# A change to a kernel

A Trainium2 kernel in raw Bass. Each change is traced through the code before it is run; then its result is given, and at the end why.

## The inputs

From the reference program:

~~~python
kernel_name = 'mk_gnn_resnorm_d4_gnn_r16_df1ee5'
~~~

The reference program's inputs, by name, type and shape:

~~~text
x: float32 [6250, 128]
src: int32 [106250]
dst: int32 [106250]
edge_attr_128: float32 [106250, 128]
edge_attr_3: float32 [106250, 3]
L0_gnn_W: float32 [128, 128]
L0_gnn_attn_l: float32 [128]
L0_gnn_attn_r: float32 [128]
L1_gnn_global_feat: float32 [1, 128]
L1_gnn_W_c: float32 [384, 128]
L1_gnn_b_c: float32 [128]
L1_gnn_W1: float32 [128, 128]
L1_gnn_b1: float32 [128]
L1_gnn_W2: float32 [128, 128]
L1_gnn_b2: float32 [128]
L1_gnn_W3: float32 [128, 128]
L1_gnn_b3: float32 [128]
L2_gnn_W1: float32 [128, 128]
L2_gnn_as1: float32 [128]
L2_gnn_ad1: float32 [128]
L2_gnn_We1: float32 [3, 128]
L2_gnn_ae1: float32 [128]
L2_gnn_b1: float32 [128]
L2_gnn_g1: float32 [128]
L2_gnn_be1: float32 [128]
L2_gnn_W2: float32 [128, 128]
L2_gnn_as2: float32 [128]
L2_gnn_ad2: float32 [128]
L2_gnn_We2: float32 [3, 128]
L2_gnn_ae2: float32 [128]
L2_gnn_b2: float32 [128]
L2_gnn_g2: float32 [128]
L2_gnn_be2: float32 [128]
L2_gnn_W3: float32 [128, 128]
L2_gnn_as3: float32 [128]
L2_gnn_ad3: float32 [128]
L2_gnn_We3: float32 [3, 128]
L2_gnn_ae3: float32 [128]
L2_gnn_b3: float32 [128]
L2_gnn_g3: float32 [128]
L2_gnn_be3: float32 [128]
L3_gnn_W1: float32 [5, 128, 128]
L3_gnn_b1: float32 [5, 128]
L3_gnn_W2: float32 [5, 128, 128]
L3_gnn_b2: float32 [5, 128]
L3_gnn_bn1_g: float32 [5, 128]
L3_gnn_bn1_b: float32 [5, 128]
L3_gnn_bn2_g: float32 [5, 128]
L3_gnn_bn2_b: float32 [5, 128]
L3_gnn_bn3_g: float32 [5, 128]
L3_gnn_bn3_b: float32 [5, 128]
~~~

## The kernel

This version passes the check below. Parts that the changes do not touch are left out, as marked.

~~~python
from contextlib import ExitStack
import concourse.bass as bass
from concourse import mybir
F32 = mybir.dt.float32
BF16 = mybir.dt.bfloat16
F16 = mybir.dt.float16
F32R = mybir.dt.float32r
I32 = mybir.dt.int32
ALU = mybir.AluOpType
ACT = mybir.ActivationFunctionType
AX = mybir.AxisListType
P = 128
N = 6250
E = 106250
D = 128
NB = -(-N // P)
GB = 5
NBP = -(-NB // (2 * GB)) * 2 * GB
NP = NBP * P
W = 4
TE = W * P
T = -(-E // TE)
TP = T + 1
U = 16
NG = 8
RT = 16
# ... lines 27 to 30 left out
K = -(-(T + NB - 1) // U) * U
KJ = -(-K // P)
KP = KJ * P
KW = KP * W
# ... lines 35 to 38 left out
PE_LAG, DVE_LAG, ACT_LAG = 7, 8, 6
# ... lines 40 to 43 left out
FIRST = 14
EARLY = 86
STORED = T // 2
RUN = 16
NV = -(-(W * T) // RUN)
NH = 3
PAIR = 2
C = D + 4
DEN, FS, MAX, ER = 0, 1, D + 1, D + 2
R = D + 1
RC = D + 2
# ... lines 55 to 61 left out
ET = W * T
DUMP = NB * P
BINS = NB + 1
HT = ET // 2
# ... lines 66 to 68 left out
RG = 4
# ... lines 70 to 74 left out
AT = -(-E // P)
# ... lines 76 to 88 left out
GROUPS = -(-NB // GS)
XE = 3
X0 = 2 * GROUPS - 2
assert X0 + -(-NB // XE) + 2 < NB
PAD_DST = NBP * P
L2VECS = ("b", "g", "be")
GVECS = ("b1", "b2", "bn1_g", "bn1_b", "bn2_g", "bn2_b", "bn3_g", "bn3_b")
def build(nc, a, out):
    ctx = ExitStack()
    with ctx:
        pe, dve, act, pool, sp = nc.tensor, nc.vector, nc.scalar, nc.gpsimd, nc.sync
        def sb(name, cols, dt=F32, parts=P):
# ... lines 101 to 107 stand in the diff
        mask_rows = dram("mask_rows", (KP + NG, P, TE), BF16)
        tail_rows = dram("tail_rows", (L1U * P, D))
        gat_rows = dram("gat_rows", (NP, RC))
        gathered = dram("gathered_0", (T // PAIR, P, PAIR * W * RC))
        sums_t = dram("sums_t", (P, NP))
        by_src = dram("by_src", (ET * P, RC))
        counts = dram("counts", ((NB + 1) * P * NWIN, WD), F16)
        adj = counts.rearrange("(i p w) c -> i p (w c)", p=P, w=NWIN)
        of_steps = dram("of_steps", (2, P, AK))
        step_rows = dram("step_rows", (2, AK), I32)
        joint = dram("joint", (1, 1))
        joint_at = dram("joint_at", (1, 1), I32)
        sorted_ids = dram("sorted_ids", (ET, 2 * P))
        X = sb("x_nodes", NBP * D)
        XTa = sb("xT_a", NP)
        XTb = sb("xT_b", NP)
        ident = sb("ident", P)
# ... lines 125 to 129 left out
        vec = sb("vectors", 128)
        aff = sb("affine", 2)
# ... lines 132 to 135 left out
        rows5 = [sb(f"rows5_{h}", GB * D) for h in range(2)]
        Wcur = sb("w_cur", D + 2)
# ... lines 138 to 140 left out
        er0 = sb("er_0", NBP)
# ... lines 142 to 145 left out
        S = gsb("state", NBP * C)
# ... lines 147 to 151 left out
        src_cols = gsb("src_cols", ET)
        dst_cols = gsb("dst_cols", ET)
        Wext = gsb("w_ext", 4 * (D + 2))
        src_idx = gsb("src_idx", ET, I32)
        extra = gsb("extra_counts", NV * NBP, F16)
        staging = gsb("gat_stage", 2 * GB * RC)
        gst = [staging[:, h * GB * RC:(h + 1) * GB * RC] for h in range(2)]
        al_cols = gsb("al_cols", 4 * KW + AHEAD * W)
        ring = gsb("ring", RT * W * RC)
# ... lines 161 to 172 left out
        PS = ctx.enter_context(nc.psum_tensor("ps", [P, 8 * 512], F32))
# ... lines 174 to 198 left out
        def end_phase(pool_dmas=()):
            for name, count in pool_dmas:
                pool.wait_ge(q[name], count)
            if pool_dmas:
                pool.dma_reset(sem_range)
            nc.all_engine_barrier(sems_to_clear=sem_range)
        def settled(eng):
            eng.sem_inc(q["open"], 1)
        class Serial:
            def __init__(self):
                self.counts = {"chain": 0, "load2": 0}
                self.last = ()
            def wait(self, eng):
                for name in self.last:
                    eng.wait_ge(q[name], self.counts[name])
            def together(self, *steps):
                for eng in {id(eng): eng for eng, *_ in steps}.values():
                    self.wait(eng)
                after = set()
                for eng, ins, *inc in steps:
                    name = "load2" if eng is pool and inc else "chain"
                    ins().then_inc(q[name], *(inc or [1]))
                    self.counts[name] += (inc or [1])[0]
                    after.add(name)
                self.last = tuple(sorted(after))
            def __call__(self, *step):
                self.together(step)
        def xb(t, c=D):
            return t[:, :].rearrange("p (b c) -> p b c", c=c)
        Xb, Sb = xb(X), xb(S, C)
        Sf = Sb[:, :, FS:FS + D]
        row = lambda v: v.rearrange("(a n) -> a n", a=1)
        col = lambda v: v.rearrange("(n a) -> n a", a=1)
        VB = {}
        def vcol(name):
            if name not in VB:
# ... lines 235 to 240 stand in the diff
                                           fill=1.0, base=0, pattern=[[-1, P]], channel_multiplier=1))
        s(pool, lambda: pool.iota(iota_p[:, :], pattern=[[0, 1]], base=0, channel_multiplier=1,
                                  allow_small_or_imprecise_dtypes=True))
# ... lines 244 to 283 stand in the diff
            load(Wst[:, i * D:(i + 1) * D], w)
        load(vcol("gf"), a["L1_gnn_global_feat"].rearrange("a n -> n a"))
        for v in ("b_c", "b1", "b2", "b3"):
            load(vcol("L1" + v), col(a["L1_gnn_" + v]))
        for l in range(3):
            for v in L2VECS:
                load(vcol(f"L2{v}{l}"), col(a[f"L2_gnn_{v}{l + 1}"]))
        g0 = len(VB)
        for l in range(GIN):
            for v in GVECS:
# ... lines 294 to 337 stand in the diff
        DVE_ROWS = [(SLOT, AHEAD), (BC, 1), (BC, -DVE_LAG)]
        ACT_ROWS = [(BC, 0), (NEED, AHEAD)]
        change = XTb[0:1, 3072:3072 + KP]
        s = Serial()
        s(pool, lambda: pool.iota(kcol, pattern=[[P, KJ]], base=0, channel_multiplier=1,
# ... lines 343 to 348 stand in the diff
        s(dve, lambda: dve.tensor_copy(XTb[0:1, 3072:3072 + T], firsts))
        s(dve, lambda: dve.tensor_tensor(start_row[:, 0:T], start_row[:, 0:T], XTb[0:1, 3072:3072 + T], ALU.add))
        s(dve, lambda: dve.memset(start_row[:, T:TP], float(T + NB - 1)))
        for o in range(0, TP, 512):
            n = min(512, TP - o)
            s(pe, lambda: pe.matmul(PS[:, o:o + n], ones[0:1, :], start_row[:, o:o + n], start=True, stop=True))
        s.together(*[(dve, lambda j=j: dve.tensor_scalar(XTb[:, 4096 + j * 512:4096 + j * 512 + TP], PS[:, 0:TP],
                                                         kcol[:, j:j + 1], 0.0, ALU.is_le, ALU.add,
                                                         accum_out=tcol[:, j:j + 1])) for j in range(KJ)])
# ... lines 358 to 375 stand in the diff
        s(dve, lambda: dve.tensor_copy(dlocB, dlocR))
# ... lines 377 to 395 stand in the diff
        s(dve, lambda: dve.tensor_scalar(tabR[:, 2 * KJ:3 * KJ], tcol, float(T - 1), 1.0, ALU.min, ALU.add))
        s(dve, lambda: dve.tensor_copy(tI, tcol))
        s(dve, lambda: dve.tensor_scalar(tI, tI, RT - 1, None, ALU.bitwise_and))
        s(dve, lambda: dve.tensor_copy(tabR[:, KJ:2 * KJ], tI))
        s(dve, lambda: dve.tensor_scalar(tabR[:, KJ:2 * KJ], tabR[:, KJ:2 * KJ], float(W * RC), None, ALU.mult))
        s(pe, lambda: pe.transpose(PS[0:3 * KJ, 0:P], tabR, ident[:, :]))
        s(dve, lambda: dve.tensor_copy(rows5[0][0:3 * KJ, 0:P].bitcast(I32), PS[0:3 * KJ, 0:P]))
        steptab = XTb[0:1, 0:3 * KP].bitcast(I32)
        s.together(*[(sp, lambda r=r, o=r * KP: sp.dma_start(
            steptab[:, o:o + KP].rearrange("a (j p) -> a j p", p=P),
            rows5[0][r * KJ:(r + 1) * KJ, 0:P].bitcast(I32)), 16) for r in range(3)])
        rowtab = lambda r, o, n=K: steptab[:, r * KP + o:r * KP + o + n]
        of_row = lambda t, c, i: t[:, :].rearrange("a (k c) -> a k c", c=c)[:, :, i]
        s.together((dve, lambda: dve.memset(act_tab[:, :], 0)), (dve, lambda: dve.memset(dve_tab[:, :], 0)),
                   (dve, lambda: dve.memset(pe_tab[:, :], 0)))
        s(dve, lambda: dve.memset(of_row(act_tab, 2, 1), T))
        s.together(*[(dve, lambda t=t, c=c, i=i, r=r, lead=lead: dve.tensor_copy(
            of_row(t, c, i)[:, PAD - lead:PAD - lead + K], rowtab(r, 0)))
            for t, c, wanted in ((act_tab, 2, ACT_ROWS), (dve_tab, 4, DVE_ROWS), (pe_tab, 1, PE_ROWS)) for i, (r, lead) in enumerate(wanted)])
        s(dve, lambda: dve.memset(change, 0.0))
        s(dve, lambda: dve.tensor_tensor(change[:, 0:K - 1], rowtab(BC, 1, K - 1), rowtab(BC, 0, K - 1), ALU.subtract))
        s(dve, lambda: dve.tensor_scalar(change, change, MASKED / C, None, ALU.mult))
# ... lines 418 to 423 stand in the diff
        for l in range(3):
            w0 = VB[f"We{l}0"]
            s(pe, lambda: pe.matmul(PS[:, 3 * l:3 * l + 3], vcol(f"ae{l}").to_broadcast([P, P]),
# ... lines 427 to 449 stand in the diff
            hits = [XTa[:, i * size:(i + 1) * size] for i in range(15)] + \
                [XTb[:, i * size:(i + 1) * size] for i in range(15)] + \
                [ring[:, i * size:(i + 1) * size] for i in range(20)]
            hit = [v.bitcast(BF16) for v in hits]
            assert len(hit) >= BINS
            block = al_cols[:, 0:HT].bitcast(BF16)
            strip = al_cols[:, 416:512].bitcast(BF16)
            earlier = al_cols[:, 512:576].bitcast(BF16)
            choose = al_cols[:, 576:608].bitcast(F16)
            below, lower = al_cols[:, 640:768], al_cols[:, 768:896]
            count, cum = S[:, ET:2 * ET], S[:, 5 * KW:5 * KW + ET]
# ... lines 461 to 466 left out
            def constants():
# ... lines 468 to 473 left out
                s.wait(pe)
                s.wait(dve)
            def count_bins():
# ... lines 477 to 483 left out
                m.then_inc(q["product"], 1)
# ... lines 485 to 492 left out
            def bin_starts():
                dve.wait_ge(q["product"], 1)
# ... lines 495 to 505 left out
            def rank_bins():
                s.wait(pe)
                for b in range(BINS):
                    if b >= 4:
                        pe.wait_ge(q["summed"], b - 3)
                    for h in range(2):
                        to = PS[:, b % 4 * 1024 + h * 512:b % 4 * 1024 + h * 512 + HT]
# ... lines 513 to 532 left out
        def edge_scores(s):
            def to_cols(src, dst):
                s.together(*[(pe, lambda i=i: pe.transpose(PS[:, 2048 + i * P:2048 + (i + 1) * P],
                                                           src[:, i * P:(i + 1) * P], ident[:, :]))
                             for i in range(KJ * W)])
                s(dve, lambda: dve.tensor_copy(dst.rearrange("p (j k w) -> p j w k", j=KJ, w=W),
                                               PS[:, 2048:2048 + KW].rearrange("p (j w k) -> p j w k", j=KJ, w=W)))
# ... lines 540 to 549 left out
        def extra_counts(s):
# ... lines 551 to 569 left out
            def make(v):
                if v == 0:
                    s.wait(act)
                if v >= 8:
                    act.wait_ge(q["product"], v - 7)
# ... lines 575 to 579 left out
            for r in range(NV):
                for i in range(masks_before(r), masks_before(r + 1)):
                    make_masks(i)
                dve.wait_ge(q["product"], (r + 1) * RUN)
                dve.tensor_copy(extra[:, r * NBP:(r + 1) * NBP], PS[:, r % 4 * 512:r % 4 * 512 + NBP]
                                ).then_inc(q["evac"], 1)
            for v in range(ET):
# ... lines 587 to 590 left out
                pe.matmul(PS[:, r % 4 * 512:r % 4 * 512 + NBP], one[v % 8][:, 0:P], one[v % 8][:, P:size],
                          start=v % RUN == 0, stop=v % RUN == RUN - 1).then_inc(q["product"], 1)
# ... lines 593 to 595 left out
        def masks_before(r):
            groups = ET // L1U
            return 0 if r == 0 else min(NMADE, LATE - BEGIN + (r - 1) * RUN * (groups - LATE) // ET)
        def load_numbers(i):
            b = i % MADE
            if i >= MADE:
                sp.wait_ge(q[f"st{b}"], 16 * (i // MADE))
            sp.dma_start(made[b].rearrange("p (s e) -> p s e", e=TE),
                         dloc_rows[i * MS:(i + 1) * MS, :].rearrange("(a s) e -> a s e", a=1)
                         .to_broadcast([P, MS, TE])).then_inc(q[f"dl{b}"], 16)
# ... lines 606 to 609 left out
        def store_masks(i):
            b = i % MADE
            sp.wait_ge(q["m_ready"], i + 1)
            sp.dma_start(mask_rows[i * MS:(i + 1) * MS, :, :].rearrange("s p e -> p s e"),
                         made[b].rearrange("p (s e) -> p s e", e=TE)).then_inc(q[f"st{b}"], 16)
        def sort_rows():
# ... lines 616 to 622 left out
            for g in range(n):
# ... lines 624 to 628 left out
                src = rows_of[g * L1U * P:(g + 1) * L1U * P, :] if g < n - 1 else tail_rows
                for eng in (sp, act):
                    if g >= RG:
                        eng.wait_ge(q[f"rows{b}"], 16 * L1U * (g // RG))
                sp.dma_start(buf(b)[:, :, 0:D], tiled(src)).then_inc(q[f"ld{b}"], 16)
# ... lines 634 to 637 left out
                for o, t in ((D, src_cols), (D + 1, dst_cols)):
                    act.activation(buf(b)[:, :, o], t[:, g * L1U:(g + 1) * L1U], ACT.Copy).then_inc(q["stage"], 1)
# ... lines 640 to 643 left out
                pool.wait_ge(q["stage"], 2 * (g + 1))
# ... lines 645 to 650 left out
            for b in range(MADE):
                sp.wait_ge(q[f"st{b}"], 16 * len(range(b, NMADE, MADE)))
# ... lines 653 to 718 left out
        def adjacency_steps():
# ... lines 720 to 785 left out
            full = AT // P
# ... lines 787 to 812 left out
            s.wait(sp)
# ... lines 814 to 820 left out
        def turn():
            with pe.Fori(0, HALF) as it:
                for h in range(2):
                    pe.wait_ge(q["stage"], it * 2 + h + 1)
                    pe.wait_ge(q["evac"], it * 2 + h + 1)
                    for u in range(GB):
                        pe.transpose(PS[:, h * 1024 + u * D:h * 1024 + (u + 1) * D],
                                     rows5[h][:, u * D:(u + 1) * D], ident[:, :]).then_inc(q["mm"], 1)
        def node_to_feature(t, c, dst):
            src = group_src(t, c)
            pe.sem_inc(q["mm"], 2 * GB)
            dve.sem_inc(q["evac"], 2)
            with act.Fori(0, HALF) as it:
                for h in range(2):
                    act.wait_ge(q["mm"], it * (2 * GB) + (h + 1) * GB)
                    act.activation(rows5[h][:, :].rearrange("p (b c) -> p b c", c=D), src(it * 2 + h),
                                   ACT.Copy).then_inc(q["stage"], 1)
            turn()
            with dve.Fori(0, HALF) as it:
                for h in range(2):
                    dve.wait_ge(q["mm"], it * (2 * GB) + (h + 3) * GB)
                    dve.tensor_copy(dst[:, bass.ds((it * 2 + h) * (GB * P), GB * P)],
                                    PS[:, h * 1024:h * 1024 + GB * P]).then_inc(q["evac"], 1)
            end_phase()
        def feature_to_node(src, t, c, func, scale, shift):
            pe.sem_inc(q["mm"], 2 * GB)
            dve.sem_inc(q["evac"], 2)
            with act.Fori(0, HALF) as it:
                for h in range(2):
                    act.wait_ge(q["mm"], it * (2 * GB) + (h + 1) * GB)
                    act.activation(rows5[h][:, :], src[:, bass.ds((it * 2 + h) * (GB * P), GB * P)],
                                   func, bias=shift, scale=scale).then_inc(q["stage"], 1)
            turn()
            with dve.Fori(0, HALF) as it:
                for h in range(2):
                    dve.wait_ge(q["mm"], it * (2 * GB) + (h + 3) * GB)
# ... lines 857 to 860 left out
        def linear(src, w, dst, bias, func=None, scale=None, shift=None, second=None, norm=None):
            if func is not None:
                with act.Fori(0, NCH // 2) as it:
                    for h in range(2):
                        act.wait_ge(q["mm"], it * 2 + h + 1)
                        act.activation(rows5[h][:, 0:CH], src[:, bass.ds((it * 2 + h) * CH, CH)], func,
                                       bias=shift, scale=scale).then_inc(q["stage"], 1)
# ... lines 868 to 927 left out
        def conv_out(bias, gamma, beta):
# ... lines 929 to 936 left out
            def stage(it, h):
                dve.wait_ge(q["mm"], it * (2 * GB) + (h + 1) * GB)
                settled(dve)
                dve.tensor_tensor(rows5[h][:, :].rearrange("p (b c) -> p b c", c=D), group_src(S, C)(it * 2 + h),
                                  w[:, bass.ds((it * 2 + h) * GB, GB)].rearrange("p (b a) -> p b a", a=1)
                                  .to_broadcast([P, GB, D]), ALU.mult).then_inc(q["stage"], 1)
# ... lines 943 to 967 left out
        def layer_norm():
            st = XTa[:, 0:6 * NBP]
# ... lines 970 to 1013 left out
        def project(keep):
            if keep:
                dve.memset(Sb[:, :, DEN], 1.0).then_inc(q["memset"], 1)
            W2 = D + 2
# ... lines 1018 to 1022 left out
            def stage(g, h):
                act.wait_ge(q["mm"], g + 1)
                act.activation(rows5[h][:, :], XTa[:, bass.ds(g * (GB * P), GB * P)],
                               ACT.Identity, bias=aff[:, 1:2], scale=aff[:, 0:1]).then_inc(q["stage"], 1)
            def rows_out(it, h):
                act.wait_ge(q["mm"], it * 2 + h + 3)
                act.wait_ge(q[f"st{h}"], it * 16 + 16)
                for b0, n in ((0, 3), (3, GB - 3)):
                    v = PS[:, h * 1024 + b0 // 3 * 512:h * 1024 + b0 // 3 * 512 + n * W2]
                    act.activation(gst[h][:, b0 * RC:(b0 + n) * RC].rearrange("p (b c) -> p b c", c=RC)[:, :, 1:RC],
                                   v.rearrange("p (b c) -> p b c", c=W2)[:, :, 0:R], ACT.Copy
                                   ).then_inc(q["out"], 1)
# ... lines 1035 to 1053 left out
            with dve.Fori(0, HALF) as it:
                for h in range(2):
                    dve.wait_ge(q["out"], (it * 2 + h) * 2 + 6)
                    for b0, n in ((0, 3), (3, GB - 3)):
                        o = h * 1024 + b0 // 3 * 512
                        v = PS[:, o:o + n * W2].rearrange("p (b c) -> p b c", c=W2)
                        st = S[:, bass.ds((it * 2 + h) * (GB * C) + b0 * C, n * C)] \
                            .rearrange("p (b c) -> p b c", c=C)
                        if keep:
                            dve.tensor_copy(st[:, :, FS:FS + D], v[:, :, 0:D])
                            dve.tensor_scalar(st[:, :, MAX:MAX + 1], v[:, :, D:D + 1], cur[:, 3:4], None, ALU.add)
                            to = st[:, :, ER:ER + 1]
                        else:
                            to = er0[:, b0:][:, bass.ds((it * 2 + h) * GB, n)].rearrange("p (b a) -> p b a", a=1)
                        last = dve.tensor_copy(to, v[:, :, D + 1:D + 2])
# ... lines 1069 to 1082 left out
        def counts_of(eng, regs):
            to = count_regs[eng.engine][0:len(regs)]
# ... lines 1085 to 1127 left out
        def gather_first_layer(begin, end):
            first, pairs = begin // PAIR, (end - begin) // PAIR
# ... lines 1130 to 1144 left out
            def load(it, g):
                sp.dma_start(ring[:, g * W * RC:(g + 1) * W * RC],
                             gathered[bass.ds(it * (RT // PAIR // 2) + g // PAIR // 2, 1), :,
                                      g % PAIR * W * RC:(g % PAIR + 1) * W * RC].rearrange("a p c -> (a p) c")
                             ).then_inc(q[f"rows{g}"], 16)
# ... lines 1150 to 1190 left out
        NODE, COL, BLOCK = range(3, 6)
        LIMIT = {BC: (0, NB * C), SLOT: (0, (RT - 1) * W * RC), NEED: (1, T), NODE: (0, NB * P), COL: (0, ET - W),
                 BLOCK: (FS, NB * C + FS)}
        def pipeline(eng, body, lag, table, rows, every, first=None, U=U, K=K):
# ... lines 1195 to 1220 left out
        def gat_edges(al0, streamed=False, turn=None):
# ... lines 1222 to 1280 left out
            def pe_body(n, u, have, look):
# ... lines 1282 to 1289 left out
                if have(7):
# ... lines 1291 to 1297 left out
                    m.then_inc(q["product"], 1)
# ... lines 1299 to 1317 left out
            def dve_body(n, u, have, look):
                m = sm[u % 8]
                if have(0):
# ... lines 1321 to 1325 left out
                    dve.tensor_tensor_reduce(out=m[:, 0:TE], in0=spread(u)[:, 0:TE],
                                             in1=mask[g], scale=1.0,
                                             scalar=m[:, TE + 1:TE + 2], op0=ALU.add, op1=ALU.min,
                                             accum_out=m[:, TE:TE + 1]).then_inc(q["masked"], 1)
                if have(8):
                    v = (u - 8) % U
                    st = S[:, bass.ds(look(BC, -DVE_LAG), R)]
                    dve.wait_ge(q["product"], n - 7)
# ... lines 1334 to 1354 left out
            def act_body(n, u, have, look):
# ... lines 1356 to 1367 left out
                if have(6):
                    v = (u - 6) % U
                    act.wait_ge(q["transposed"], n - 5)
                    if have(10):
                        act.wait_ge(q["product"], n - 9)
                    act.activation(pw[v % 4], bank(BP + v % 2, TE), ACT.Copy).then_inc(q["pw_ready"], 1)
# ... lines 1374 to 1396 left out
            if not streamed:
                for i in range(2 * STREAMS):
                    act.wait_ge(q[f"st{i}"], 16 * K // 2)
# ... lines 1400 to 1402 left out
        def source_sums():
            dve.memset(S[:, :], 0.0).then_inc(q["memset"], 1)
# ... lines 1405 to 1412 left out
            def load(g, h, done=None):
                if done is not None:
                    sp.wait_ge(q["product"], done)
                    sp.wait_ge(q["stage"], g * 2 - 6)
                sp.dma_start(ring[:, h * group:(h + 1) * group].rearrange("p (t c) -> p t c", c=RC),
                             by_src[bass.ds(g * (RG * TE), RG * TE), :].rearrange("(t p) c -> p t c", p=P)
                             ).then_inc(q[f"ld{h}"], 16)
            for h in range(RG):
                load(h, h)
            loads, pairs = T // RG, (EARLY - FIRST) // PAIR
# ... lines 1423 to 1431 left out
            with act.Fori(0, T // RT) as it:
                for h in range(RG):
                    act.wait_ge(q[f"ld{h}"], it * 16 + 16)
                    v = ring[:, h * group:(h + 1) * group].rearrange("p (t c) -> p t c", c=RC)
                    for o, to in ((D, src_cols), (D + 1, dst_cols)):
                        act.activation(to[:, bass.ds((it * RG + h) * (RG * W), RG * W)], v[:, :, o], ACT.Copy
                                       ).then_inc(q["stage"], 1)
            def pe_body(n, u, have, look):
# ... lines 1440 to 1445 left out
                m.then_inc(q["product"], 1)
            def dve_body(n, u, have, look):
                if have(0):
                    dve.wait_ge(q["stage"], look(NEED, 0))
                    if have(4):
                        dve.wait_ge(q["product"], n - 3)
# ... lines 1452 to 1456 left out
                if have(2):
                    v = (u - 2) % SU
                    st = S[:, bass.ds(look(BLOCK, -2), D)]
                    dve.wait_ge(q["product"], n - 1)
                    if have(3):
                        dve.wait_ge(q["summed"], n - 2)
                    dve.tensor_tensor(st, st, bank(v % 4, D), ALU.add).then_inc(q["summed"], 1)
# ... lines 1464 to 1467 left out
        def second_layer(l, following):
# ... lines 1469 to 1476 left out
            def rectify(w):
                if w >= 2:
                    act.wait_ge(q["mm"], w - 1)
                act.activation(rows5[w % 2][:, 0:width_of(w)], XTa[:, w * WD:w * WD + width_of(w)], ACT.Relu,
                               bias=aff[:, 1:2], scale=aff[:, 0:1]).then_inc(q["stage"], 1)
# ... lines 1482 to 1493 left out
            def pe_program():
                for w in range(NWIN):
                    pe.wait_ge(q["stage"], w + 1)
# ... lines 1497 to 1501 left out
            def dve_program():
                for w in range(NWIN):
                    dve.wait_ge(q["mm"], w + 1)
                    settled(dve)
                    dve.bn_stats(stat[:, w * 6:w * 6 + 6], bank(w % 4, min(WD, N - w * WD))).then_inc(q["stats"], 1)
# ... lines 1507 to 1514 left out
        def aggregate(l, first):
# ... lines 1516 to 1525 left out
            def sp_program():
                sp.dma_start(wst(7), a["L3_gnn_W2"][bass.ds(l, 1), :, :].rearrange("a i o -> (a i) o")
                             ).then_inc(q["load"], 16)
                for n in range(2 * NB):
                    k, i = divmod(n, NB)
                    before = n - len(part0) if k == 0 else n - len(part1) if i >= len(part1) else NB - 1
                    if n == NB:
                        sp.wait_ge(q["stage"], GROUPS)
# ... lines 1534 to 1536 left out
                    c0, c1 = edges[k]
                    sp.dma_start(tile_at(n), adj[i, :, c0:c1]).then_inc(q[sem_at(n)], 16)
                sp.wait_ge(q["load"], 16)
            def pieces(n, begin, end):
                k, i = divmod(n, NB)
                c0, c1 = edges[k]
# ... lines 1543 to 1546 left out
            def ready(eng, n):
                eng.wait_ge(q[sem_at(n)], 16 * use_at(n))
                if n >= 2:
                    eng.wait_ge(q["product"], n - 1)
            def dve_widen(n):
                k, i = divmod(n, NB)
                c0, c1 = edges[k]
# ... lines 1554 to 1563 left out
            def act_widen(n):
                k, i = divmod(n, NB)
                c0, c1 = edges[k]
# ... lines 1567 to 1571 left out
            def rectify(g):
# ... lines 1573 to 1575 left out
                act.activation(rows5[g % 2][:, 0:n], XTb[:, g * GS * P:g * GS * P + n], ACT.Copy if first else ACT.Relu,
                               **({} if first else dict(bias=aff[:, 1:2], scale=aff[:, 0:1]))).then_inc(q["stage"], 1)
# ... lines 1578 to 1580 left out
            def high(g):
                act.wait_ge(q["mm"], g + 1)
                act.activation(of(g, 0), space(g).rearrange("p (b c) -> p b c", c=D), ACT.Copy).then_inc(q["act_a"], 1)
# ... lines 1584 to 1648 left out
            def turn_group(g):
                pe.wait_ge(q["stage"], g + 1)
                if g >= 2:
                    pe.wait_ge(q["evac"], g - 1)
                for j in range(len(blocks_of(g))):
                    m = pe.matmul(space(g)[:, j * D:(j + 1) * D], rows5[g % 2][:, j * P:(j + 1) * P], wst(6),
                                  start=True, stop=True)
                m.then_inc(q["mm"], 1)
# ... lines 1657 to 1663 left out
            def product(n):
# ... lines 1665 to 1677 left out
                m.then_inc(q["product"], 1)
            def pe_program():
                turn_group(0)
                turn_group(1)
                for n in range(2 * NB):
# ... lines 1683 to 1688 left out
                    if n == NB - 1:
                        s.wait(pe)
                    if n % NB == NB - 1:
                        for w in parts[n // NB]:
                            for x in range(3):
                                m = pe.matmul(bank_of(w), V3[0:NV, x * D:(x + 1) * D],
                                              run_hit[0:NV, w * WD:w * WD + width_of(w)], start=False, stop=x == 2)
                            m.then_inc(q["summed"], 1)
            sp_program()
            act_program()
            dve_program()
# ... lines 1700 to 1712 stand in the diff
        adjacency_steps()
        node_to_feature(S, C, XTb)
        s = Serial()
        s.together((sp, lambda: sp.dma_start(sums_t[:, :], XTb[:, :]), 16), (dve, lambda: dve.memset(S[:, :], 0.0)))
        s.together((dve, lambda: dve.memset(Sb[:, :, MAX], EMPTY)),
                   (dve, lambda: dve.tensor_copy(Sb[:, :, ER], er0[:, :])))
        s.wait(dve)
        end_phase()
        gat_edges(0, streamed=True)
        def divide_state():
            s = Serial()
# ... lines 1724 to 1736 left out
        def softplus_layer(src, w, dst, bias, tmp):
# ... lines 1738 to 1741 left out
            with pe.Fori(0, NCH // 2) as it:
                for h in range(2):
                    pe.wait_ge(q["evac"], it * 2 + h + 1)
                    pe.matmul(bank(h, CH), w, chunk(src, it * 2 + h), start=True, stop=True).then_inc(q["mm"], 1)
            def read(i, h):
                dve.wait_ge(q["mm"], i + 3)
                dve.tensor_scalar(chunk(dst, i), bank(h, CH), bias, None, ALU.add).then_inc(q["evac"], 1)
            def minus_abs(i):
                dve.wait_ge(q["evac"], i + 3)
                dve.scalar_tensor_tensor(chunk(tmp, i), chunk(dst, i), -1.0, chunk(dst, i), ALU.mult, ALU.min
                                         ).then_inc(q["stage"], 1)
# ... lines 1753 to 1761 left out
            for i, v in enumerate(parts):
                act.wait_ge(q["stage"], (i + 1) * NCH // 4)
# ... lines 1764 to 1771 left out
        linear(XTa, wst(0), S, c1, second=(XTb, wst(1)))
# ... lines 1773 to 1800 left out
        s.wait(sp)
# ... lines 1802 to 1806 left out
        s.wait(sp)
# ... lines 1808 to 1834 left out
        s.wait(sp)
# ... lines 1836 to 1847 left out
        S = sb("last_state", NBP * C)
# ... lines 1849 to 1852 left out
        sp.dma_start(out[0:full * P, :].rearrange("(b p) f -> p b f", p=P), Xb[:, 0:full, :]).then_inc(q["out"], 16)
        sp.dma_start(out[full * P:N, :], Xb[0:N - full * P, full, :]).then_inc(q["out"], 16)
# ... lines 1855 to 1874 left out
~~~

## The check

Each version is built for the chip and then run in the instruction-level simulator with its race detector on. The run must end, and the outputs must be finite and agree with the reference within bounds. A version can fail by a data race, a semaphore race, a deadlock, NaN or inf, wrong values, a read of memory that it has not written, or a refusal by the build. The simulator fills memory that was never written with NaN and refuses most reads of bytes that still belong to an earlier tile.

## Change 1, to the kernel above

~~~diff
--- before.py
+++ after.py
@@ -101,7 +101,6 @@
             return ctx.enter_context(nc.sbuf_tensor(name, [parts, cols], dt))
         def dram(name, shape, dt=F32):
             return nc.dram_tensor(name, shape, dt).ap()
-        src_pad = dram("src_pad", (TP, TE), I32)
         dst_pad = dram("dst_pad", (TP, TE), I32)
         ea3_pad = dram("ea3_pad", (TP, TE * 3))
         dloc_rows = dram("dloc_rows", (KP + NG, TE), BF16)
@@ -235,6 +234,7 @@
                 VB[name] = len(VB)
             return vec[:, VB[name]:VB[name] + 1]
         s = Serial()
+        dve.memset(vec[:, :], 0.0).then_inc(q["memset"], 1)
         s(pool, lambda: pool.memset(ones[:, :], 1.0))
         s(pool, lambda: pool.memset(ident[:, :], 0.0))
         s(pool, lambda: pool.affine_select(out=ident[:, :], in_=ident[:, :], compare_op=ALU.not_equal,
@@ -244,40 +244,72 @@
         s(pool, lambda: pool.iota(iota_row[:, :], pattern=[[1, P]], base=0, channel_multiplier=0,
                                   allow_small_or_imprecise_dtypes=True))
         s(dve, lambda: dve.tensor_copy(ident_b[:, :], ident[:, :]))
-        s(dve, lambda: dve.memset(XTa[:, :], 0.0))
+        zero_rows = ring[:, RT * W * RC - D:RT * W * RC]
+        s(dve, lambda: dve.memset(zero_rows, 0.0))
+        s(dve, lambda: dve.memset(XTa[0:1, 0:3 * (TE * TP - E)], 0.0))
         s(dve, lambda: dve.memset(X[:, (NB - 1) * D:], 0.0))
-        s(dve, lambda: dve.memset(vec[:, :], 0.0))
+        s(dve, lambda: dve.memset(S[:, 0:KW].bitcast(I32), DUMP))
+        s(dve, lambda: dve.memset(S[:, 5 * KW:6 * KW].bitcast(I32), PAD_DST))
         s(dve, lambda: dve.memset(small[:, :], 0.0))
         for h in range(2):
             s(dve, lambda: dve.memset(gst[h], 1.0))
         pad_i = XTb[0:1, 0:TE * TP - E].bitcast(I32)
-        dump_i = XTb[0:1, 2048:2048 + TE * TP - E].bitcast(I32)
-        s(dve, lambda: dve.memset(dump_i, DUMP))
         s(dve, lambda: dve.memset(pad_i, PAD_DST))
         flat = lambda t: t.rearrange("t e -> (t e)")
-        zeros = XTa[:, 0:D]
-        loads = []
+        others = []
         def load(dst, src):
-            loads.append((dst, src))
+            others.append((dst, src))
         full = N // P
-        load(Xb[:, 0:full, :], a["x"][0:full * P, :].rearrange("(b p) f -> p b f", p=P))
-        load(Xb[0:N - full * P, full, :], a["x"][full * P:N, :])
-        for pad, name, fill in ((src_pad, "src", dump_i), (dst_pad, "dst", pad_i)):
-            load(flat(pad)[0:E].rearrange("(p c) -> p c", p=125), a[name].rearrange("(p c) -> p c", p=125))
-            load(row(flat(pad)[E:]), fill)
-        load(flat(ea3_pad)[0:3 * E].rearrange("(p c) -> p c", p=125),
-             a["edge_attr_3"].rearrange("(p c) k -> p (c k)", p=125))
-        n_pad = 3 * (TE * TP - E)
-        load(row(flat(ea3_pad)[3 * E:]), XTa[0:1, 0:n_pad])
+        W2 = D + 2
+        XC = NBP // GB
+        run_i = XTb[0:NV, 2047:2048].bitcast(I32)
+        firsts = XTb[0:1, 1024:1024 + T].bitcast(I32)
+        srcR = S[:, 0:KW].bitcast(I32)
+        dstT = S[:, 5 * KW:6 * KW].bitcast(I32)
+        whole_tiles = E // TE
+        score_cols = [vcol(f"{x}{l}") for l in range(4) for x in ("as", "ad")]
+        score_vecs = [a[n] for n in ("L0_gnn_attn_l", "L0_gnn_attn_r", *[f"L2_gnn_{x}{l}" for l in (1, 2, 3)
+                                                                         for x in ("as", "ad")])]
+        gat_w = [a["L0_gnn_W"]] + [a[f"L2_gnn_W{l}"] for l in (1, 2, 3)]
+        left = T * TE - E
+        with nc.allow_non_contiguous_dma(reason="vectors laid along partitions"):
+            sp.dma_start(firsts, row(a["dst"][0:1 + (T - 1) * TE:TE])).then_inc(q["ld0"], 16)
+            sp.dma_start(run_i, col(a["dst"][0:E:RUN * P])).then_inc(q["ld0"], 16)
+            sp.dma_start(flat(dst_pad)[0:E].rearrange("(p c) -> p c", p=125),
+                         a["dst"].rearrange("(p c) -> p c", p=125)).then_inc(q["ld1"], 16)
+            sp.dma_start(flat(ea3_pad)[0:3 * E].rearrange("(p c) -> p c", p=125),
+                         a["edge_attr_3"].rearrange("(p c) k -> p (c k)", p=125)).then_inc(q["ld1"], 16)
+            for l in range(4):
+                act.dma_start(Wext[:, l * W2:l * W2 + D], gat_w[l]).then_inc(q["ld3"], 16)
+            for to, v in zip(score_cols, score_vecs):
+                act.wait_ge(q["memset"], 1)
+                act.dma_start(to, col(v)).then_inc(q["ld3"], 16)
+            for g in range(NB // XC):
+                act.dma_start(Xb[:, g * XC:(g + 1) * XC, :],
+                              a["x"][g * XC * P:(g + 1) * XC * P, :].rearrange("(b p) f -> p b f", p=P)
+                              ).then_inc(q[f"got{g}"], 16)
+            act.dma_start(Xb[:, NB // XC * XC:full, :],
+                          a["x"][NB // XC * XC * P:full * P, :].rearrange("(b p) f -> p b f", p=P)
+                          ).then_inc(q[f"got{NB // XC}"], 16)
+            s.wait(act)
+            act.dma_start(Xb[0:N - full * P, full, :], a["x"][full * P:N, :]).then_inc(q[f"got{NB // XC}"], 16)
+            s.wait(sp)
+            sp.dma_start(row(flat(dst_pad)[E:]), pad_i).then_inc(q["ld1"], 16)
+            sp.dma_start(row(flat(ea3_pad)[3 * E:]), XTa[0:1, 0:3 * (TE * TP - E)]).then_inc(q["ld1"], 16)
+            for to, name in ((srcR, "src"), (dstT, "dst")):
+                sp.dma_start(to[:, 0:TE], a[name][0:P * TE].rearrange("(p e) -> p e", e=TE)).then_inc(q["ld2"], 16)
+                sp.dma_start(to[0:whole_tiles - P, TE:2 * TE],
+                             a[name][P * TE:whole_tiles * TE].rearrange("(p e) -> p e", e=TE)).then_inc(q["ld2"], 16)
+                sp.dma_start(to[whole_tiles - P:whole_tiles - P + 1, TE:TE + E - whole_tiles * TE],
+                             row(a[name][whole_tiles * TE:E])).then_inc(q["ld2"], 16)
+            ea_all = ring[0:125, 2 * GB * P:2 * GB * P + 3 * E // 125]
+            sp.dma_start(ea_all, a["edge_attr_3"].rearrange("(p c) k -> p (c k)", p=125)).then_inc(q["ld4"], 16)
         tail0 = (ET // L1U - 1) * L1U * P
         load(tail_rows[0:E - tail0, :], a["edge_attr_128"][tail0:E, :])
         left = L1U * P - (E - tail0)
         for r in range(0, left, P):
             n = min(P, left - r)
-            load(tail_rows[E - tail0 + r:E - tail0 + r + n, :], XTa[0:n, 0:D])
-        gat_w = [a["L0_gnn_W"]] + [a[f"L2_gnn_W{l}"] for l in (1, 2, 3)]
-        for l in range(4):
-            load(Wext[:, l * (D + 2):l * (D + 2) + D], gat_w[l])
+            load(tail_rows[E - tail0 + r:E - tail0 + r + n, :], zero_rows[0:n, :])
         l1w = [a["L1_gnn_W_c"][0:D, :], a["L1_gnn_W_c"][D:2 * D, :], a["L1_gnn_W_c"][2 * D:3 * D, :],
                a["L1_gnn_W1"], a["L1_gnn_W2"], a["L1_gnn_W3"]]
         for i, w in enumerate(l1w):
@@ -294,44 +326,82 @@
                 vcol(f"G{v}{l}")
         for i, v in enumerate(GVECS):
             load(vec[:, g0 + i:g0 + GIN * len(GVECS):len(GVECS)], a["L3_gnn_" + v].rearrange("l n -> n l"))
-        for l, (n1, n2) in enumerate([("L0_gnn_attn_l", "L0_gnn_attn_r")] +
-                                     [(f"L2_gnn_as{l}", f"L2_gnn_ad{l}") for l in (1, 2, 3)]):
-            load(vcol(f"as{l}"), col(a[n1]))
-            load(vcol(f"ad{l}"), col(a[n2]))
         for l in range(3):
             load(vcol(f"ae{l}"), col(a[f"L2_gnn_ae{l + 1}"]))
             w0 = len(VB)
             for c in range(3):
                 vcol(f"We{l}{c}")
             load(vec[:, w0:w0 + 3], a[f"L2_gnn_We{l + 1}"].rearrange("c n -> n c"))
-        for eng in (sp, act):
-            s.wait(eng)
         with nc.allow_non_contiguous_dma(reason="vectors laid along partitions"):
-            for i, (dst, src) in enumerate(loads):
-                (sp, act)[i % 2].dma_start(dst, src).then_inc(q["load"], 16)
-            run_i = XTb[0:NV, 2047:2048].bitcast(I32)
-            sp.dma_start(run_i, col(a["dst"][0:E:RUN * P])).then_inc(q["load"], 16)
-            firsts = XTb[0:1, 1024:1024 + T].bitcast(I32)
-            sp.dma_start(firsts, row(a["dst"][0:1 + (T - 1) * TE:TE])).then_inc(q["load"], 16)
-        for eng in (pe, dve, act, pool, sp):
-            eng.wait_ge(q["load"], 16 * (len(loads) + 2))
-        end_phase()
+            for dst, src in others:
+                sp.dma_start(dst, src).then_inc(q["load"], 16)
+        def project_first(s):
+            turned = [ring[:, h * GB * P:(h + 1) * GB * P] for h in range(2)]
+            n = NBP // GB
+            s.wait(pe)
+            s.wait(act)
+            def turn_group(g):
+                pe.wait_ge(q[f"got{min(g * GB // XC, NB // XC)}"], 32 if g * GB // XC == NB // XC else 16)
+                if g >= 1:
+                    pe.wait_ge(q["stage"], 2 * g)
+                for u in range(GB):
+                    m = pe.transpose(PS[:, 6 * 512 + u * P:6 * 512 + (u + 1) * P], Xb[:, g * GB + u, :], ident[:, :])
+                m.then_inc(q["transposed"], 1)
+            def multiply(g):
+                pe.wait_ge(q["stage"], 2 * g + 2)
+                if g >= 1:
+                    pe.wait_ge(q["out"], 4 * g)
+                for u in range(GB):
+                    o = 512 + u // 3 * 512 + u % 3 * W2
+                    m = pe.matmul(PS[:, o:o + W2], turned[g % 2][:, u * P:(u + 1) * P], Wext[:, 0:W2], start=True,
+                                  stop=True)
+                m.then_inc(q["product"], 1)
+            def stage(g):
+                act.wait_ge(q["transposed"], g + 1)
+                if g >= 2:
+                    act.wait_ge(q["product"], g - 1)
+                for c0, c1 in ((0, 512), (512, GB * P)):
+                    act.activation(turned[g % 2][:, c0:c1], PS[:, 6 * 512 + c0:6 * 512 + c1], ACT.Copy
+                                   ).then_inc(q["stage"], 1)
+            def rows_out(g):
+                act.wait_ge(q["product"], g + 1)
+                if g >= 2:
+                    act.wait_ge(q["st0"], 16 * (g - 1))
+                for b0, m in ((0, 3), (3, GB - 3)):
+                    v = PS[:, 512 + b0 // 3 * 512:512 + b0 // 3 * 512 + m * W2].rearrange("p (b c) -> p b c", c=W2)
+                    act.activation(gst[g % 2][:, b0 * RC:(b0 + m) * RC].rearrange("p (b c) -> p b c", c=RC)[:, :, 1:RC],
+                                   v[:, :, 0:R], ACT.Copy).then_inc(q["out"], 1)
+                    act.activation(er0[:, g * GB + b0:g * GB + b0 + m].rearrange("p (b a) -> p b a", a=1),
+                                   v[:, :, D + 1:W2], ACT.Copy).then_inc(q["out"], 1)
+            def store(g):
+                act.wait_ge(q["out"], 4 * g + 4)
+                act.dma_start(gat_rows[g * GB * P:(g + 1) * GB * P, :].rearrange("(b p) f -> p b f", p=P),
+                              gst[g % 2].rearrange("p (b c) -> p b c", c=RC)).then_inc(q["st0"], 16)
+            turn_group(0)
+            for g in range(n):
+                multiply(g)
+                if g + 1 < n:
+                    turn_group(g + 1)
+            for g in range(n):
+                stage(g)
+                if g:
+                    rows_out(g - 1)
+                    store(g - 1)
+            rows_out(n - 1)
+            store(n - 1)
         start_row = XTb[0:1, 2048:2048 + TP]
         kcol = small[:, 0:KJ]
         tcol = small[:, 8:8 + KJ]
         bcol = small[:, 16:16 + KJ]
         b128 = small[:, 24:24 + KJ]
         tcol_i = step_idx[:, :]
-        srcR = S[:, 0:KW].bitcast(I32)
         dstR = S[:, KW:2 * KW].bitcast(I32)
         eaR = S[:, 2 * KW:5 * KW]
         tabR = small[:, 32:32 + 3 * KJ]
         tI = small[:, 48:48 + KJ].bitcast(I32)
-        ea_all = XTb[0:125, 3584:3584 + 3 * E // 125]
         dlocR = XTa[:, 0:KW]
         srcF = XTa[:, KW:2 * KW]
         alR = XTa[:, 2 * KW:3 * KW]
-        dstT = S[:, 5 * KW:6 * KW].bitcast(I32)
         dlocB = XTa[:, 3 * KW:4 * KW].bitcast(BF16)[:, 0:KW]
         BC, SLOT, NEED = range(3)
         PE_ROWS = [(SLOT, -PE_LAG)]
@@ -343,6 +413,32 @@
                                   allow_small_or_imprecise_dtypes=True))
         s(pool, lambda: pool.iota(start_row, pattern=[[1, TP]], base=0, channel_multiplier=0,
                                   allow_small_or_imprecise_dtypes=True))
+        def to_cols(src, dst):
+            s.together(*[(pe, lambda i=i: pe.transpose(PS[:, 2048 + i * P:2048 + (i + 1) * P],
+                                                       src[:, i * P:(i + 1) * P], ident[:, :]))
+                         for i in range(KJ * W)])
+            s(dve, lambda: dve.tensor_copy(dst.rearrange("p (j k w) -> p j w k", j=KJ, w=W),
+                                           PS[:, 2048:2048 + KW].rearrange("p (j w k) -> p j w k", j=KJ, w=W)))
+        pe.wait_ge(q["ld3"], 16 * 12)
+        s.together(*[(pe, lambda l=l: pe.transpose(PS[:, (12 + l) * D:(13 + l) * D], Wext[:, l * W2:l * W2 + D],
+                                                   ident[:, :])) for l in range(4)])
+        s(dve, lambda: dve.tensor_copy(rows5[0][:, 0:4 * D], PS[:, 12 * D:16 * D]))
+        s.together(*[(pe, lambda l=l, v0=VB[f"as{l}"]: pe.matmul(PS[:, 1536 + 2 * l:1536 + 2 * l + 2],
+                                                                 rows5[0][:, l * D:(l + 1) * D], vec[:, v0:v0 + 2],
+                                                                 start=True, stop=True)) for l in range(4)])
+        dve.wait_ge(q["ld3"], 16 * 12)
+        s(dve, lambda: dve.tensor_scalar(xb(Wext, W2)[:, :, D:W2], PS[:, 1536:1544].rearrange("p (l c) -> p l c", c=2),
+                                         -1.0, None, ALU.mult))
+        project_first(s)
+        dve.wait_ge(q["ld2"], 96)
+        s(dve, lambda: dve.tensor_copy(srcF, srcR))
+        to_cols(srcF, alR)
+        s.together((dve, lambda: dve.tensor_copy(src_cols[:, :], alR[:, 0:ET])),
+                   (dve, lambda: dve.tensor_copy(src_idx[:, :], alR[:, 0:ET])),
+                   (dve, lambda: dve.tensor_copy(dlocR, dstT)))
+        to_cols(dlocR, alR)
+        s(dve, lambda: dve.tensor_copy(dst_cols[:, :], alR[:, 0:ET]))
+        dve.wait_ge(q["ld0"], 32)
         s(dve, lambda: dve.tensor_scalar(firsts, firsts, 7, None, ALU.logical_shift_right))
         s(dve, lambda: dve.memset(firsts[:, 0:1], 0))
         s(dve, lambda: dve.tensor_copy(run_dst[0:NV, :], run_i))
@@ -358,18 +454,12 @@
         s(dve, lambda: dve.tensor_scalar(tcol, tcol, 1.0, None, ALU.subtract))
         s(dve, lambda: dve.tensor_tensor(bcol, kcol, tcol, ALU.subtract))
         s(dve, lambda: dve.tensor_scalar(b128, bcol, float(P), None, ALU.mult))
-        s.together((dve, lambda: dve.tensor_copy(tcol_i, tcol)), (dve, lambda: dve.memset(S[:, 0:KW], 0.0)),
-                   (dve, lambda: dve.memset(S[:, 5 * KW:6 * KW], 0.0)))
+        s(dve, lambda: dve.tensor_copy(tcol_i, tcol))
         def by_step(j, dst, tab, w):
             return pool, lambda: pool.indirect_dma_start(dst[:, j * w:(j + 1) * w], None, tab[:, :],
                                                          bass.IndirectOffsetOnAxis(tcol_i[:, j:j + 1], 0)), 16
-        def by_tile(j, to, pad):
-            n = min(P, T - j * P)
-            return sp, lambda: sp.dma_start(to[0:n, j * TE:(j + 1) * TE], pad[j * P:j * P + n, :]), 16
-        s.together(*[by_step(j, *x) for j in range(KJ) for x in ((dstR, dst_pad, TE), (eaR, ea3_pad, 3 * TE))],
-                   *[by_tile(j, *x) for j in range(-(-T // P)) for x in ((srcR, src_pad), (dstT, dst_pad))],
-                   (act, lambda: act.dma_start(ea_all, a["edge_attr_3"].rearrange("(p c) k -> p (c k)", p=125)), 16))
-        s(dve, lambda: dve.tensor_copy(srcF, srcR))
+        pool.wait_ge(q["ld1"], 64)
+        s.together(*[by_step(j, *x) for j in range(KJ) for x in ((dstR, dst_pad, TE), (eaR, ea3_pad, 3 * TE))])
         s(dve, lambda: dve.tensor_copy(dlocR, dstR))
         s.together(*[(dve, lambda j=j, v=dlocR[:, j * TE:(j + 1) * TE]: dve.tensor_scalar(
             v, v, b128[:, j:j + 1], None, ALU.subtract)) for j in range(KJ)])
@@ -377,19 +467,7 @@
         s.together((sp, lambda: sp.dma_start(dloc_rows[0:KP, :].rearrange("(j p) e -> p j e", p=P),
                                              dlocB.rearrange("p (j e) -> p j e", e=TE)), 16),
                    (sp, lambda: sp.dma_start(dloc_rows[KP:KP + NG, :], dlocB[0:NG, 0:TE]), 16))
-        def to_cols(src, dst):
-            s.together(*[(pe, lambda i=i: pe.transpose(PS[:, 2048 + i * P:2048 + (i + 1) * P],
-                                                       src[:, i * P:(i + 1) * P], ident[:, :]))
-                         for i in range(KJ * W)])
-            s(dve, lambda: dve.tensor_copy(dst.rearrange("p (j k w) -> p j w k", j=KJ, w=W),
-                                           PS[:, 2048:2048 + KW].rearrange("p (j w k) -> p j w k", j=KJ, w=W)))
-        to_cols(srcF, alR)
-        s(dve, lambda: dve.tensor_copy(src_cols[:, :], alR[:, 0:ET]))
-        s(dve, lambda: dve.tensor_copy(src_idx[:, :], alR[:, 0:ET]))
-        s(dve, lambda: dve.tensor_copy(dlocR, dstT))
-        to_cols(dlocR, alR)
-        s(dve, lambda: dve.tensor_copy(dst_cols[:, :], alR[:, 0:ET]))
-        again = XTa[:, 0:ET - RUN]
+        again = XTa[:, KW:KW + ET - RUN]
         s(dve, lambda: dve.tensor_tensor(again, alR[:, RUN:ET], alR[:, 0:ET - RUN], ALU.is_equal))
         s(dve, lambda: dve.scalar_tensor_tensor(dst_cols[:, RUN:], again, 0.25, dst_cols[:, RUN:], ALU.mult, ALU.add))
         s(dve, lambda: dve.tensor_scalar(tabR[:, 0:KJ], bcol, float(C), None, ALU.mult))
@@ -418,6 +496,8 @@
         s(pe, lambda: pe.matmul(PS[:, 0:KP], ones[0:1, :], change, start=True, stop=True))
         s(dve, lambda: dve.tensor_copy(fresh[:, :], PS[:, 0:KP]))
         s(dve, lambda: dve.tensor_copy(freetab[:, :], start_row[:, TG:T + 1:TG]))
+        for eng in (pe, dve):
+            eng.wait_ge(q["load"], 16 * len(others))
         vl = small[:, 32:41]
         eam = small[:, 41:44]
         tmp3 = small[:, 48:51]
@@ -427,23 +507,19 @@
                                     vec[:, w0:w0 + 3], start=True, stop=True))
         s(dve, lambda: dve.tensor_scalar(vl, PS[:, 0:9], -1.0, None, ALU.mult))
         s(dve, lambda: dve.memset(al_cols[:, 4 * KW:], 0.0))
+        dve.wait_ge(q["ld4"], 16)
         s(dve, lambda: dve.tensor_reduce(tmp3[0:125, :], ea_all.rearrange("p (n c) -> p c n", c=3), AX.X, ALU.add))
         s(pe, lambda: pe.matmul(PS[:, 0:3], ones[0:125, :], tmp3[0:125, :], start=True, stop=True))
         s(dve, lambda: dve.tensor_scalar(eam, PS[:, 0:3], 1.0 / E, None, ALU.mult))
         for l in range(3):
             s(dve, lambda: dve.tensor_tensor(tmp3, eam, vl[:, 3 * l:3 * l + 3], ALU.mult))
             s(dve, lambda: dve.tensor_reduce(aloop[:, l:l + 1], tmp3, AX.X, ALU.add))
-        s.together(*[(pe, lambda l=l: pe.transpose(PS[:, l * D:(l + 1) * D], Wext[:, l * (D + 2):l * (D + 2) + D],
-                                                   ident[:, :])) for l in range(4)])
-        s(dve, lambda: dve.tensor_copy(rows5[0][:, 0:4 * D], PS[:, 0:4 * D]))
-        s.together(*[(pe, lambda l=l, v0=VB[f"as{l}"]: pe.matmul(PS[:, 2 * l:2 * l + 2], rows5[0][:, l * D:(l + 1) * D],
-                                                                 vec[:, v0:v0 + 2], start=True, stop=True))
-                     for l in range(4)])
-        s(dve, lambda: dve.tensor_scalar(xb(Wext, D + 2)[:, :, D:D + 2], PS[:, 0:8].rearrange("p (l c) -> p l c", c=2),
-                                         -1.0, None, ALU.mult))
         c1 = vcol("c1")
         s(pe, lambda: pe.matmul(PS[:, 0:1], Wst[:, 2 * D:3 * D], vcol("gf"), start=True, stop=True))
         s(dve, lambda: dve.tensor_tensor(c1, PS[:, 0:1], vcol("L1b_c"), ALU.add))
+        act.wait_ge(q["st0"], 16 * NBP // GB)
+        s(dve, lambda: dve.memset(aff[:, 0:1], 1.0))
+        s(dve, lambda: dve.memset(aff[:, 1:2], 0.0))
         end_phase([("load2", s.counts["load2"])])
         def positions():
             size = HT
@@ -1700,13 +1776,6 @@
             pe_program()
             norm_affine(gv["bn1_g"], gv["bn1_b"], NWIN, s)
             end_phase()
-        s = Serial()
-        s(dve, lambda: dve.memset(aff[:, 0:1], 1.0))
-        s(dve, lambda: dve.memset(aff[:, 1:2], 0.0))
-        s(dve, lambda: dve.tensor_copy(Wcur[:, :], Wext[:, 0:D + 2]))
-        end_phase()
-        node_to_feature(X, D, XTa)
-        project(False)
         positions()
         sort_rows()
         source_sums()
~~~

### Trace

1. Inventory of the diff.
   - `src_pad` is removed.
   - `vec` is zeroed by DVE with an increment of `memset`.
   - The whole-`XTa` memset shrinks to row 0. `zero_rows` moves to `ring`. `S` receives DUMP and PAD_DST fills.
   - The loads split over `ld0`..`ld4`, `got0`..`got4` and `load`.
   - `project_first` is new: `ring`, PSUM banks 1, 2, 6, 7, `stage`, `out`, `transposed`, `product`, `st0`.
   - `to_cols` and the attention columns move earlier, and `again` moves to `XTa[:, KW:]`.
   - `ea_all` moves to `ring`. Late waits on `load`, `ld4` and `st0` are added, with the `aff` memsets.
   - The old `node_to_feature(X...)` and `project(False)` go.

2. Constants. NB=49, NBP=50, GB=5, T=208, TP=209, K=256, KJ=2, KW=1024, ET=832, RC=W2=130, XC=10. `ring` has 16*4*130=8320 columns. `turned` takes 0..1280, `ea_all` 1280..3830, `zero_rows` 8192..8320. They are disjoint.

3. Does the new initial data match the old? Whole tiles are 207: 128 go to the first half and 79 to partitions 0..78 of the second. Partition 79 receives 106250-105984=266 entries. The rest keeps DUMP 6272 or PAD_DST 6400, as the old pads held. Only columns 0..832 of `alR` reach `src_cols` and `dst_cols`, so tiles past 207 do not matter. This closes.

4. `vec` ordering. ACT runs `act.wait_ge(q["memset"], 1)` before its column loads. SP passes `s.wait(sp)`, whose target counts later DVE work, and DVE is strict FIFO. The pairs `as{l}`, `ad{l}` are created adjacent, so `vec[:, v0:v0 + 2]` is right. `ld3` totals 4+8=12 DMAs and its waits ask for 192, the total.

5. X loads. `got0`..`got3` carry one DMA each; `got4` carries blocks 40..47 and the partial block 48. Group 0 waits got0>=16, group 5 reads blocks 25..29 and waits got2>=16, group 9 reads 45..49 and waits got4>=32. The partial block follows `s.wait(act)`, hence the memset of blocks 48 and 49. The definitions of `got*` and `ld4` are in left-out lines.

6. PSUM. Transposes fill 3072..3712 (banks 6, 7); products start at 512 and 1024 (banks 1, 2). The chain uses bank 3 for scores, 2048..3072 (banks 4, 5) for `to_cols`, and bank 0 afterwards. PE reaches `to_cols` only after all ten groups. No bank is shared across ACT, DVE and PE at once, apart from pairs guarded by semaphores.

7. Can PE and ACT deadlock? PE: turn 0, multiply 0, turn 1, multiply 1. Multiply 1 needs stage>=4 and out>=4. ACT: stage 0, stage 1, rows 0, store 0. Stage 1 needs transposed>=2, from turn 1; rows 0 needs product>=1. Both precede multiply 1. Middle trip: stage 5 needs transposed>=6 and product>=4, so multiply 3 has left `turned[1]`. Last: multiply 9 needs stage>=20 and out>=36, from rows 8, which ACT issues after stage 9. It runs through.

8. Contents. `gst` was set to 1.0, columns 1..129 take 129 product columns, and `er0` takes column 129. `Wext[:, 0:W2]` was completed by the DVE score write before `s.wait(pe)`. The values replace those of the removed projection.

9. `XTa` row 0 is the source of the `ea3_pad` tail DMA: 3*758=2274 columns, counted on `ld1`. DVE then waits only `ld2`>=96 and writes `srcF` (1024..2048), `alR` (2048..3072) and `dlocR`. Is the read finished? The `ld1` DMA and the later `ld2` DMAs are on SP's queue, and the first `ld2` loads span 128 partitions, so 16 engines. The Trainium skill's DMA page says a completed later descriptor on one engine's queue means the earlier has finished reading, though not writing. Only a read matters here, so all 16 engines completing covers it on the chip. How the detector models that rule is not printed; some doubt stays.

10. Stores of `gat_rows`. Lines:
   - `act.wait_ge(q["st0"], 16 * (g - 1))` in `rows_out(g)` for g>=2;
   - `act.dma_start(gat_rows..., gst[g % 2]...).then_inc(q["st0"], 16)` in `store(g)`.

   ACT order: rows 0, store 0, stage 2, rows 1, store 1, stage 3, rows 2. At rows 2 the wait is st0>=16, and both store 0 and store 1 have been issued, so 32 increments are pending. Does anything hold store 1 until store 0 is done? `store(1)` waits only out>=8, and rows 1 has no `st0` wait. Stage 3 waits transposed>=4 and product>=2, neither tied to a store.

11. So the 16 can be met by, say, 8 engines finishing both stores while the other 8 have finished neither. Rows 2 then overwrites `gst[0]` while store 0 may still read it. The DMA page of the Trainium skill says exactly that two DMAs in flight sharing one semaphore let a threshold pass before the earlier one lands, and asks for one semaphore per in-flight slot. The per-engine read rule of step 9 does not help, since engines are unordered with each other. Middle trip: rows 5 waits 64 with stores 0..4 issued, 80 in all. Last: rows 9 waits 128 with 144 issued. The old `project` used `st{h}`, one per half; this code uses `st0` for both halves.

12. Remaining waits. `ld0` 32 of two DMAs, `ld1` 64 of four, `ld2` 96 of six, `ld4` one, `load` its total, and the final `st0` 160 of ten stores: each asks for the full total and closes. `again` overwrites `srcF`, already used. The `aff` memsets touch nothing that `project_first` reads. Pool's gathers follow `ld1`>=64.

13. Forecast. Counts, shapes and dependencies otherwise agree. The fault most plainly supported is the `st0` wait met by increments of two in-flight stores, first at group 2. The `XTa` overwrite is a weaker data-race candidate. The version is expected to be stopped for a semaphore race, with doubt about whether the detector orders DMAs of one queue.

Verdict before the run: it fails with a semaphore race (chance of passing: 36 in 100).

### Result

The version failed with a semaphore race.

~~~text
SemaphoreRace: DVE (I-64) waits for semaphore $100 chain >= 6, which can be met by Pool (I-159) (incremented it to 6) and also by DVE (I-62) (incremented it to 8): on hardware the wait may pass after either.
~~~

## Trying a fix

DVE I-64, by the count, is the `zero_rows` memset. It wants chain 6: five Pool steps, then I-62, the `ident_b` copy. The change removed the `end_phase()` between loads and tables but kept the second `s = Serial()` after `change`. That object starts with an empty `last`, so the `kcol` iota, likely Pool I-159, follows `iota_row` unheld and makes 6; `start_row` makes 7 and I-62 makes 8. One phase needs one continuing chain, so the second object goes; restoring the barrier would undo the overlap. Two neighbouring gaps are closed too: the shared `st0` of steps 10 and 11 gets one semaphore per half, and DVE waits for `ld1` before `srcF` overwrites the row that the tail DMA of step 9 reads.

~~~diff
--- before.py
+++ after.py
@@ -367,5 +367,5 @@
                 act.wait_ge(q["product"], g + 1)
                 if g >= 2:
-                    act.wait_ge(q["st0"], 16 * (g - 1))
+                    act.wait_ge(q[f"st{g % 2}"], 16 * (g // 2))
                 for b0, m in ((0, 3), (3, GB - 3)):
                     v = PS[:, 512 + b0 // 3 * 512:512 + b0 // 3 * 512 + m * W2].rearrange("p (b c) -> p b c", c=W2)
@@ -377,5 +377,5 @@
                 act.wait_ge(q["out"], 4 * g + 4)
                 act.dma_start(gat_rows[g * GB * P:(g + 1) * GB * P, :].rearrange("(b p) f -> p b f", p=P),
-                              gst[g % 2].rearrange("p (b c) -> p b c", c=RC)).then_inc(q["st0"], 16)
+                              gst[g % 2].rearrange("p (b c) -> p b c", c=RC)).then_inc(q[f"st{g % 2}"], 16)
             turn_group(0)
             for g in range(n):
@@ -409,5 +409,4 @@
         ACT_ROWS = [(BC, 0), (NEED, AHEAD)]
         change = XTb[0:1, 3072:3072 + KP]
-        s = Serial()
         s(pool, lambda: pool.iota(kcol, pattern=[[P, KJ]], base=0, channel_multiplier=1,
                                   allow_small_or_imprecise_dtypes=True))
@@ -431,4 +430,5 @@
                                          -1.0, None, ALU.mult))
         project_first(s)
+        dve.wait_ge(q["ld1"], 64)
         dve.wait_ge(q["ld2"], 96)
         s(dve, lambda: dve.tensor_copy(srcF, srcR))
@@ -518,5 +518,6 @@
         s(pe, lambda: pe.matmul(PS[:, 0:1], Wst[:, 2 * D:3 * D], vcol("gf"), start=True, stop=True))
         s(dve, lambda: dve.tensor_tensor(c1, PS[:, 0:1], vcol("L1b_c"), ALU.add))
-        act.wait_ge(q["st0"], 16 * NBP // GB)
+        for h in range(2):
+            act.wait_ge(q[f"st{h}"], 16 * NBP // GB // 2)
         s(dve, lambda: dve.memset(aff[:, 0:1], 1.0))
         s(dve, lambda: dve.memset(aff[:, 1:2], 0.0))
~~~

The `kcol` iota now waits for the whole earlier chain, so every later increment is ordered behind those already counted. Each half has five stores, hence 80 at the end; `rows_out(9)` asks 64 of four. The `ld1` wait asks its full total and depends on nothing DVE does later. The risk left is a further fault hidden by the first, in left-out lines or in memory that the removed full `XTa` memset used to write. Chance of passing: 77 in 100.

The patched version passed the check.

The run confirms that the chain restart, `st0` and `ld1` edits pass together; it tests none alone, and no chip ran the version. Removing the second `s = Serial()` cures the reported race. It gives up an early `kcol` iota, which now waits for DVE's memsets too. The `ld1` wait may be more order than needed, since step 9 derives the read's end from SP's rings. Carrying `counts` and `last` into the new object would mend it too.

## Why change 1 failed

The rule that decides: an increment that a `wait_ge` did not count is safe when it is ordered after the wait, or after the increments counted; ordered after neither, it races if it can meet the wait in place of a counted one. The `Serial` code obeys it only while one count follows one uncleared semaphore. Before the change, `nc.all_engine_barrier(sems_to_clear=sem_range)` protected the restart; that `sem_range` covers `chain` stands in left-out lines.

A chip would likely be harmed (not run). After the restart, the copy into `rows5[0]` waits for 2+4=6, a value already reached, so nothing holds it behind the PE transposes. The Trainium skill, in "Trainium Architecture — The Big Picture", says engines synchronise only through semaphores.

The trace in hindsight. The forecast was right, but by a wrong cause: steps 10 and 11 blamed `st0`, while the message names `chain`. Step 1 omitted the deleted `end_phase()`, and no step traced the kept `s = Serial()`.
Step 8 is false: "completed by the DVE score write before `s.wait(pe)`". That wait asks for 12, while the first sequence alone brings 15.
Step 5 is false in "The partial block follows `s.wait(act)`, hence the memset": that wait asks for 15, and the two extra Pool increments and PE's eight, which after the restart wait only for 2 and 7, can make up that number in place of DVE's.
Step 6 is false in "pairs guarded by semaphores": the bank 3 copy's target of 6 is met early.
Step 13 is false: "Counts, shapes and dependencies otherwise agree".
The `st0` hazard of steps 10 and 11 is real, though no run reported it; the patched version alternates `st0` and `st1`, so it lacks it. Step 9's doubt about the detector stays open: the message does not name the `XTa` access, and the patched version orders it by the `ld1` wait, which no run tested alone.

To carry over. When a change removes a barrier that clears semaphores, look for every counter object created afresh behind it and compare its first targets with the value the semaphore still holds, including engines whose first step there waits for nothing.
